# A change to a kernel

A Trainium2 kernel in raw Bass. Each change is traced through the code before it is run; then its result is given, and at the end why.

## The inputs

From the reference program:

~~~python
kernel_name = 'mk_flamingo_gated_d1_seqx_r8_1c1614'
~~~

The reference program's inputs, by name, type and shape:

~~~text
x: float32 [64, 128, 128]
ctx_512: float32 [64, 77, 64]
g_xattn: float32 [1]
g_ffn: float32 [1]
L0_xattn_Wq: float32 [128, 128]
L0_xattn_bq: float32 [128]
L0_xattn_Wk: float32 [64, 128]
L0_xattn_bk: float32 [128]
L0_xattn_Wv: float32 [64, 128]
L0_xattn_bv: float32 [128]
L0_xattn_Wo: float32 [128, 128]
L0_xattn_bo: float32 [128]
L0_ffn_Wg: float32 [128, 8]
L0_ffn_bg: float32 [8]
L0_ffn_W1: float32 [8, 128, 512]
L0_ffn_b1: float32 [8, 512]
L0_ffn_W2: float32 [8, 512, 128]
L0_ffn_b2: float32 [8, 128]
~~~

## The kernel

This version passes the check below. Parts that the changes do not touch are left out, as marked.

~~~python
from contextlib import ExitStack
import concourse.bass as bass
from concourse import mybir
F32 = mybir.dt.float32
F32R = mybir.dt.float32r
BF16 = mybir.dt.bfloat16
I32 = mybir.dt.int32
ALU = mybir.AluOpType
ACT = mybir.ActivationFunctionType
AX = mybir.AxisListType
HEADS = 16
DK = 8
EPS = 1e-5
HI = 64
LK = 78
def at(eng, sem, value):
    if not isinstance(value, int) or value > 0:
        eng.wait_ge(sem, value)
def flamingo(nc, x, ctx_in, g_xattn, g_ffn, Wq, bq, Wk, bk, Wv, bv, Wo, bo, Wg, bg, W1, b1, W2, b2, out):
    B, T, D = x.shape
    KV, DC = ctx_in.shape[1:]
    CB = 4
    QUADS = B // CB
    XB = 8
    LOADS = B // XB
    HALF = HEADS // 2
    RK = KV - HI
    RR = HALF * RK
    CH = 4
    PAIR = 2 * DK
    CT = 2 * PAIR
    SCALE = float(1.0 / (DK ** 0.5))
    E, _, F = W1.shape
    FC = F // 128
    TILE = 256
    SUB = TILE // 128
    TILES = 2 * B * T // TILE + E
    ROWS_DEEP = 4
    RB = 4
    PICKS = 4
# ... lines 41 to 43 left out
    BUNDLE = O_B2 + D
    NORMS = B + 8
    es = ExitStack()
    with es:
        routed = nc.dram_tensor("routed", (TILES * TILE, D + 1), F32, kind="Internal").ap()
        expert_out = nc.dram_tensor("expert_out", (2 * B * T + 2 * TILE, D), F32, kind="Internal").ap()
        def sb(name, shape, dt=F32):
            return es.enter_context(nc.sbuf_tensor(name, shape, dt))
        def ps(name, shape, dt=F32):
            return es.enter_context(nc.psum_tensor(name, shape, dt))
        def sem(name):
            return es.enter_context(nc.semaphore(name))
        ident = sb("ident", [128, 128])
        neg_ident = sb("neg_ident", [128, 128], F32R)
        head16 = sb("head16", [128, HEADS])
# ... lines 59 to 83 left out
        rden = sb("rden", [T, HALF, 2])
        cc = sb("cc", [T, 2, D])
        tT = sb("tT", [128, 3 * T])
        stats1 = sb("stats1", [T, 6])
        stats2 = sb("stats2", [T, 6])
# ... lines 89 to 93 left out
        centred = sb("centred", [T, 2, D])
        xn = sb("xn", [T, 2, 2, D])
        wg = sb("wg", [D, E])
        bg_rows = sb("bg_rows", [T, E])
        rank_e = sb("rank_e", [T, E])
        ones = sb("ones", [T, T], BF16)
        before = sb("before", [T, T], BF16)
        logits = sb("logits", [T, B, E])
        probs = sb("probs", [T, B, E])
        row_stat = sb("row_stat", [T, B])
        top = sb("top", [T, B, 2])
        onehot = sb("onehot", [T, B, 2, E])
        chosen = sb("chosen", [T, B, E], BF16)
        weight = sb("weight", [T, B, 2])
        scan = sb("scan", [T, 2, B, E])
        place = sb("place", [T, B, E])
        slot_f = sb("slot_f", [T, B, 2])
        slots = sb("slots", [T, B, 2], I32)
        ntile = sb("ntile", [T, E])
        ntile_i = sb("ntile_i", [T, E], I32)
        cum = sb("cum", [T, 2, E])
        first_row = sb("first_row", [T, E])
        tile_no = sb("tile_no", [1, TILES])
        reached = sb("reached", [1, TILES, E - 1])
        tile_f = sb("tile_f", [1, TILES])
        tile_expert = sb("tile_expert", [1, TILES], I32)
        empty = sb("empty", [128, 2, SUB, D + 1])
        result_row = sb("result_row", [T, B, 2], I32)
        row_first = sb("row_first", [128, 2, SUB], I32)
        row_now = sb("row_now", [128, 2, SUB], I32)
        slot_now = sb("slot_now", [T, ROWS_DEEP, 2], I32)
        def part(space, start, *dims):
            size = 1
            for d in dims:
                size *= d
            view = space[:, start:start + size]
            if len(dims) == 2:
                return view.rearrange("p (a b) -> p a b", b=dims[1])
            return view.rearrange("p (a b c) -> p a b c", b=dims[1], c=dims[2])
        O_XG = max(2 * BUNDLE + 2 * FC * TILE, PICKS * RB * 2 * D)
        O_YB = O_XG + 2 * SUB * (D + 1)
        O_NROW = O_YB + 2 * SUB * D
        late = sb("late", [128, O_NROW + ROWS_DEEP * 2 * (D + 1)])
        v_pairs = late[:, 0:2 * CB * HALF * CT].rearrange("p (u b j c) -> p u b j c", u=2, b=CB, j=HALF)
        wbuf = part(late, 0, 2, BUNDLE)
        hT = part(late, 2 * BUNDLE, 2, FC, TILE)
        picked = part(late, 0, PICKS, RB, 2 * D)
        xg = part(late, O_XG, 2, SUB, D + 1)
        yb = part(late, O_YB, 2, SUB, D)
        nrow = part(late, O_NROW, ROWS_DEEP, 2, D + 1)
        w1_now = sb("w1_now", [128, 2, F], F32R)
        w1_low_now = sb("w1_low_now", [128, 2, F], F32R)
        xgT = sb("xgT", [128, 2, TILE], F32R)
        xgT_low = sb("xgT_low", [128, 2, TILE], F32R)
        s_ps = ps("s_ps", [T, 4, 512])
        pair_ps = ps("pair_ps", [128, 2, 512])
        av_ps = ps("av_ps", [T, 512])
        misc_ps = ps("misc_ps", [128, 512])
        st_ps = s_ps[:, :, :].rearrange("p (v c) n -> p v c n", v=2)
        const_made = sem("const_made")
        masks_made = sem("masks_made")
        kv_weights_in = sem("kv_weights_in")
        q_weights_in = sem("q_weights_in")
        x_in = sem("x_in")
        ctx_rows_in = [sem(f"ctx_rows_in{u}") for u in range(2)]
        gates_done = sem("gates_done")
        wo_scaled = sem("wo_scaled")
        bo_scaled = sem("bo_scaled")
        ctxT_ps = sem("ctxT_ps")
        ctxT_sb = sem("ctxT_sb")
        copies_done = sem("copies_done")
        k_ps = sem("k_ps")
        kh_done = sem("kh_done")
        k_done = sem("k_done")
        v_pairs_ps = sem("v_pairs_ps")
        v_even_done = sem("v_even_done")
        v_odd_done = sem("v_odd_done")
        v_rest_ps = sem("v_rest_ps")
        v_rest_done = sem("v_rest_done")
        km_done = sem("km_done")
        turn_ps = sem("turn_ps")
        turn_sb = sem("turn_sb")
        proj_ps = sem("proj_ps")
        qh_done = sem("qh_done")
        q_done = sem("q_done")
        s_done = sem("s_done")
        max_done = sem("max_done")
        less_done = sem("less_done")
        exp_done = sem("exp_done")
        ptA_ps = sem("ptA_ps")
        ptB_ps = sem("ptB_ps")
        ptA_sb = sem("ptA_sb")
        ptB_sb = sem("ptB_sb")
        av_done = sem("av_done")
        sums_sb = sem("sums_sb")
        back_ps = sem("back_ps")
        rden_done = sem("rden_done")
        cc_done = sem("cc_done")
        xbo_done = sem("xbo_done")
        x2_done = sem("x2_done")
        logit_done = sem("logit_done")
        stats1_done = sem("stats1_done")
        stats2_done = sem("stats2_done")
        moments1_done = sem("moments1_done")
        moments2_done = sem("moments2_done")
        var_done = sem("var_done")
        rstd_done = sem("rstd_done")
        centred_done = sem("centred_done")
        xn_done = sem("xn_done")
        chain = sem("chain")
        pool_passed = sem("pool_passed")
        dve_passed = sem("dve_passed")
        wg_in = sem("wg_in")
        experts_in = sem("experts_in")
        logits_done = sem("logits_done")
        gate_exp = sem("gate_exp")
        chosen_done = sem("chosen_done")
# ... lines 211 to 234 left out
        FIRST = -CB
        LAST_STEP = B + 5
        ALL_CONSTS = 15
        TURNS = (B - XB) // XB - 1
        CLEAR = TILES // 2 // TURNS
        def steps(eng, step):
            for k in range(FIRST, XB):
                step(k, k % XB, k // XB)
            with eng.Fori(0, TURNS) as i:
                for u in range(XB):
                    step(i * XB + (XB + u), u, i + 1)
            for k in range(B - XB, LAST_STEP):
                step(k, k % XB, k // XB)
        def has(k, lag):
            return not isinstance(k, int) or 0 <= k - lag < B
        def has_turn(k):
            return has(k, 0) or has(k, 3) or has(k, 5)
        def has_norm(k):
            return has(k, -1) or has(k, 4)
        def quad(k, u, turn):
            late_half = u // CB
            return turn * 2 + (1 + late_half), turn + late_half, u % CB
        def has_quad(k):
            return not isinstance(k, int) or 0 <= k // CB + 1 < QUADS
        def half_of(u, lag):
            b = (u - lag) % XB
            return (b // CB) % 2, b % CB
        def tile_steps(eng, step):
            for k in range(4):
                step(k, k % 2)
            with eng.Fori(0, (TILES - 4) // 2) as i:
                for u in range(2):
                    step(i * 2 + (4 + u), u)
            for k in range(TILES, TILES + 2):
                step(k, k % 2)
        def has_tile(k, lag):
            return not isinstance(k, int) or 0 <= k - lag < TILES
        @block.sync
        def _(sp):
            def load_ctx(c, u):
                if c >= 2:
                    sp.wait_ge(ctxT_ps, c - 1)
                src = ctx_in[c * CB:(c + 1) * CB]
                sp.dma_start(ctx_rows[:, u, :, 0:DC], src.rearrange("b p d -> p b d")).then_inc(ctx_rows_in[u], 16)
            def load_x(n):
                at(sp, x_in, 16 * n)
                sp.dma_start(xs[:, n * XB:(n + 1) * XB, :],
                             x[n * XB:(n + 1) * XB].rearrange("b p d -> p b d")).then_inc(x_in, 16)
# ... lines 283 to 301 left out
            def load_tile(i, u):
                if not isinstance(i, int):
                    sp.wait_ge(xgT_ps, i - 1)
                    sp.wait_ge(row_first_done, i - 1)
                sp.dma_start(xg[:, u], routed[bass.ds(i * TILE, TILE), :].rearrange("(p s) d -> p s d", s=SUB)).then_inc(xg_in[u], 16)
# ... lines 307 to 313 left out
            def load_picked(c, u):
                if not isinstance(c, int):
                    sp.wait_ge(res_done, (c - (PICKS - 1)) * RB)
                sp.dma_start(picked[:, u], expert_out[bass.ds(c * (RB * T * 2), RB * T * 2), :].rearrange(
                    "(b t c) d -> t b (c d)", b=RB, c=2)).then_inc(picked_in[u], 16)
# ... lines 319 to 324 left out
        def _(pool):
            made = [0]
            def make(instruction):
                made[0] += 1
                instruction.then_inc(const_made, 1)
                pool.wait_ge(const_made, made[0])
            make(nc.gpsimd.memset(ident[:, :], 0.0))
            make(nc.gpsimd.affine_select(out=ident[:, :], in_=ident[:, :], compare_op=ALU.not_equal, fill=1.0,
                                         base=0, pattern=[[-1, 128]], channel_multiplier=1))
            make(nc.gpsimd.memset(head16[:, :], 1.0))
# ... lines 335 to 343 left out
            def routing_consts(k):
# ... lines 345 to 357 left out
                if k == 3:
                    make(nc.gpsimd.iota(empty[:, :, :, D].bitcast(I32), pattern=[[TILE, 2], [1, SUB]],
                                        base=2 * B * T, channel_multiplier=SUB))
            def step(k, u, turn):
                if has_norm(k):
                    pool.wait_ge(var_done, k + 2)
# ... lines 364 to 368 left out
                if has(k, 0):
                    place_, j = half_of(u, 0)
                    if isinstance(k, int) and k == 0:
                        pool.wait_ge(masks_made, 11)
                    pool.wait_ge(k_done, turn * 2 + (1 + u // CB))
                    at(pool, s_done, 2 * k - 2)
                    nc.gpsimd.tensor_tensor(
# ... lines 376 to 379 left out
                if has_norm(k):
                    first = 0 if has(k, 4) else 1
                    last = 2 if has(k, -1) else 1
                    rows = xs[:, k - 4:k - 3, :] if last == 1 else (
                        xs[:, k + 1:k + 2, :] if first == 1 else xs[:, bass.ds(k - 4, 2, 5), :])
                    at(pool, xn_done, k + 1)
                    nc.gpsimd.sem_inc(pool_passed)
                    nc.gpsimd.tensor_tensor(centred[:, first:last, :], rows,
                                            mean_var[:, k + 1, first:last, 0].unsqueeze(2).broadcast_to([T, last - first, D]),
                                            ALU.subtract).then_inc(centred_done, 1)
                    pool.wait_ge(rstd_done, k + 2)
                    pool.wait_ge(centred_done, k + 2)
                    at(pool, turn_ps, k)
                    nc.gpsimd.sem_inc(pool_passed)
                    nc.gpsimd.tensor_tensor(xn[:, u % 2, first:last, :], centred[:, first:last, :],
                                            rstd[:, k + 1, first:last].unsqueeze(2).broadcast_to([T, last - first, D]),
                                            ALU.mult).then_inc(xn_done, 1)
                if has(k, 1):
# ... lines 398 to 425 left out
        def _(act):
# ... lines 427 to 429 left out
            act.dma_start(wv[DC:DC + 1, :], bv.rearrange("(a n) -> a n", a=1)).then_inc(kv_weights_in, 16)
            act.dma_start(wq[:, :], Wq).then_inc(q_weights_in, 16)
            with nc.allow_non_contiguous_dma("one bias per partition"):
                act.dma_start(bq_col[:, :], bq.rearrange("(p a) -> p a", a=1)).then_inc(q_weights_in, 16)
            act.dma_start(gate[:, 0:1], g_xattn.partition_broadcast(128)).then_inc(gates_done, 16)
            act.dma_start(gate[:, 1:2], g_ffn.partition_broadcast(128)).then_inc(gates_done, 16)
            act.dma_start(wo[:, :], Wo).then_inc(gates_done, 16)
            act.dma_start(bo_rows[:, :], bo.partition_broadcast(T)).then_inc(gates_done, 16)
            act.dma_start(wg[:, :], Wg).then_inc(wg_in, 16)
            act.dma_start(bg_rows[:, :], bg.partition_broadcast(T)).then_inc(wg_in, 16)
            def scale_projection():
                act.wait_ge(gates_done, 64)
                nc.scalar.activation(gate[:, :], gate[:, :], ACT.Tanh).then_inc(gates_done, 1)
                act.wait_ge(gates_done, 65)
                nc.scalar.activation(wo[:, :], wo[:, :], ACT.Copy, scale=gate[:, 0:1]).then_inc(wo_scaled, 1)
                nc.scalar.activation(bo_rows[:, :], bo_rows[:, :], ACT.Copy, scale=gate[:, 0:1]).then_inc(bo_scaled, 1)
                act.wait_ge(const_made, 2)
                nc.scalar.activation(neg_ident[:, :], ident[:, :], ACT.Copy, scale=-1.0).then_inc(wo_scaled, 1)
            def step(k, u, turn):
                def exponentials(x):
                    b = k - 1
                    act.wait_ge(less_done, 2 * b + (x + 1))
                    at(act, ptB_ps, 2 * b + (x - 1))
                    scores = s_ps[:, 2 * x:2 * x + 2, 0:CH * LK].rearrange("q t (r k) -> q t r k", k=LK)
                    nc.scalar.activation(p[:, x, 0:HALF * HI].rearrange("q (t r k) -> q t r k", t=2, k=HI),
                                         scores[:, :, :, 0:HI], ACT.Exp, scale=SCALE)
                    nc.scalar.activation(p[:, x, HALF * HI:HALF * KV].rearrange("q (t r k) -> q t r k", t=2, k=RK),
                                         scores[:, :, :, HI:KV], ACT.Exp, scale=SCALE).then_inc(exp_done, 1)
                def turned(b, x):
                    act.wait_ge(ptA_ps, 2 * b + (x + 1))
                    at(act, av_done, 2 * b + (x - 1))
                    nc.scalar.activation(pt[:, x, 0:CH * T], pair_ps[:, 0, :], ACT.Copy).then_inc(ptA_sb, 1)
                if has_quad(k):
                    c, _, phase = quad(k, u, turn)
                    buf = 1 - u // CB
                    if phase == 0:
                        act.wait_ge(ctxT_ps, c + 1)
                        at(act, copies_done, 2 * c)
                        nc.scalar.activation(ctxT[:, :], misc_ps[0:DC + 1, 0:CB * KV], ACT.Copy).then_inc(ctxT_sb, 1)
                    if phase == 1:
                        act.wait_ge(k_ps, c + 1)
                        at(act, km_done, 4 * c - 4)
                        nc.scalar.activation(kst[:, buf, 0, :], misc_ps[:, 0:CB * KV], ACT.Copy).then_inc(kh_done, 1)
                    if phase == 2:
                        act.wait_ge(v_pairs_ps, c + 1)
                        if isinstance(c, int) and c == 0:
                            act.wait_ge(masks_made, 10)
                        at(act, av_done, 8 * c - 8)
                        nc.scalar.activation(
                            v_pairs[0:HI, buf].rearrange("p b j c -> p (b j) c")[:, :, 0:DK],
                            misc_ps[0:HI, :].rearrange("p (j c) -> p j c", c=2 * DK)[:, :, 0:DK],
                            ACT.Copy).then_inc(v_even_done, 1)
                if has(k, 2):
                    turned(k - 2, 1)
                if has_turn(k):
                    first = 0 if has(k, 0) else (1 if has(k, 3) else 2)
                    last = 3 if has(k, 5) else (2 if has(k, 3) else 1)
                    act.wait_ge(turn_ps, k + 1)
                    nc.scalar.activation(tT[:, first * T:last * T], misc_ps[:, first * T:last * T],
                                         ACT.Copy).then_inc(turn_sb, 1)
                if has(k, 1):
                    exponentials(0)
                if has(k, 2):
                    act.wait_ge(av_done, 2 * k - 2)
                    at(act, back_ps, k - 2)
                    nc.scalar.activation(oT[:, :], av_ps[:, 0:2 * T], ACT.Copy).then_inc(sums_sb, 1)
                if has(k, 0):
                    act.wait_ge(proj_ps, k + 1)
                    at(act, s_done, 2 * k - 2)
                    nc.scalar.activation(qst[:, u % 2, 0, :], misc_ps[:, 0:T], ACT.Identity,
                                         bias=bq_col[:, 0:1]).then_inc(qh_done, 1)
                if has(k, 1):
                    exponentials(1)
                    turned(k - 1, 0)
                if isinstance(k, int):
                    if k == -1:
                        scale_projection()
                    if k == 6:
                        act.wait_ge(const_made, ALL_CONSTS)
                elif u in (2, 6):
                    v = u // 4
                    act.dma_start(routed.rearrange("(i u p s) d -> u p i (s d)", u=2, p=128, s=SUB)[
                                      v, :, bass.ds(turn * CLEAR - CLEAR, CLEAR), :],
                                  empty[:, v].rearrange("p s d -> p (s d)").unsqueeze(1).broadcast_to(
                                      [128, CLEAR, SUB * (D + 1)])).then_inc(cleared, 16)
            steps(act, step)
            act.wait_ge(logits_done, 1)
            nc.scalar.activation(probs[:, :, :], logits[:, :, :], ACT.Exp).then_inc(gate_exp, 1)
            act.wait_ge(experts_in, 16 * (3 + 2 * FC))
            nc.scalar.activation(experts[:, :, 0:F].bitcast(F32R), experts[:, :, 0:F], ACT.Copy).then_inc(w1_split, 1)
            def tile_step(k, u):
                if has_tile(k, 0):
                    act.wait_ge(xgT_ps, k + 1)
                    if has_tile(k, 2):
                        act.wait_ge(h_ps, k - 1)
                    nc.scalar.activation(xgT[:, u, :], misc_ps[:, 0:TILE], ACT.Copy).then_inc(xgT_high, 1)
                if has_tile(k, 1):
                    v = 1 - u
                    act.wait_ge(h_ps, k)
                    act.wait_ge(w2_done, k)
                    if has_tile(k, 3):
                        act.wait_ge(y_ps, k - 2)
                    for c in range(FC):
                        nc.scalar.activation(hT[:, v, c, :], st_ps[:, v, c // 2, (c % 2) * TILE:(c % 2 + 1) * TILE],
                                             ACT.Gelu_apprx_tanh, bias=wbuf[:, v, O_B1 + c:O_B1 + c + 1]).then_inc(h_sb, 1)
            tile_steps(act, tile_step)
            with act.Fori(0, B // RB) as i:
                act.wait_ge(res_done, i * RB + RB)
                act.dma_start(out[bass.ds(i * RB, RB)].rearrange("b p d -> p b d"),
                              xs[:, bass.ds(i * RB, RB), :]).then_inc(res_out, 16)
            act.wait_ge(res_out, 16 * (B // RB))
        @block.vector
        def _(dve):
            nc.vector.memset(ctx_rows[:, :, :, DC:DC + 1], 1.0).then_inc(masks_made, 1)
            nc.vector.memset(zero_eps[:, 0:1], 0.0).then_inc(masks_made, 1)
            nc.vector.memset(zero_eps[:, 1:2], EPS).then_inc(masks_made, 1)
            nc.vector.memset(half_power[:, :], -0.5).then_inc(masks_made, 1)
            nc.vector.memset(moments[:, :, :], 1.0).then_inc(masks_made, 1)
            nc.vector.memset(km[:, :, :, :, :].bitcast(F32), 0.0).then_inc(masks_made, 1)
            nc.vector.memset(v_pairs[:, :, :, :, :], 0.0).then_inc(masks_made, 1)
            nc.vector.memset(v_rest[:, :, :, :, :], 0.0).then_inc(masks_made, 1)
            dve.wait_ge(masks_made, 7)
            pairs = v_pairs.rearrange("p u b j c -> p (u b j) c")
            nc.vector.memset(pairs[0:HI, :, PAIR:PAIR + DK], 1.0).then_inc(masks_made, 1)
            nc.vector.memset(pairs[HI:128, :, PAIR + DK:CT], 1.0).then_inc(masks_made, 1)
            dve.wait_ge(const_made, 5)
            nc.vector.tensor_reduce(headmask[:, :], head16[:, :].rearrange("p (t r) -> p r t", r=CH),
                                    AX.X, ALU.add).then_inc(masks_made, 1)
            dve.wait_ge(const_made, 8)
            dve.wait_ge(masks_made, 8)
            nc.vector.tensor_copy(
                v_rest[:, :, :, :, :].rearrange("p u b x (c s d) -> p (u b x) c s d", s=2, d=PAIR)[:, :, :, 1],
                restmask[:, :].rearrange("p (c d) -> p c d", d=PAIR).unsqueeze(1).broadcast_to(
                    [RR, 2 * CB * 2, CH, PAIR])).then_inc(masks_made, 1)
            def step(k, u, turn):
                def maxima(x):
                    b = k - 1
                    dve.wait_ge(s_done, 2 * b + (x + 1))
                    at(dve, less_done, 2 * b + (x - 1))
                    nc.vector.tensor_reduce(
                        mx[:, x, :],
                        s_ps[:, 2 * x:2 * x + 2, 0:CH * LK].rearrange("q t (r k) -> q t r k", k=LK)[:, :, :, 0:KV],
                        AX.X, ALU.max).then_inc(max_done, 1)
                def turned(b, x):
                    dve.wait_ge(ptB_ps, 2 * b + (x + 1))
                    at(dve, av_done, 2 * b + (x - 1))
                    nc.vector.tensor_copy(pt[0:RR, x, CH * T:(CH + 1) * T], pair_ps[0:RR, 1, 0:T]).then_inc(ptB_sb, 1)
                if has(k, 1):
                    maxima(0)
                if has_quad(k):
                    c, _, phase = quad(k, u, turn)
                    buf = 1 - u // CB
                    if phase == 1:
                        dve.wait_ge(kh_done, c + 1)
                        nc.vector.tensor_tensor(kst[:, buf, 1, :], misc_ps[:, 0:CB * KV], kst[:, buf, 0, :].bitcast(F32),
                                                ALU.subtract).then_inc(k_done, 1)
                    if phase == 2:
                        dve.wait_ge(v_pairs_ps, c + 1)
                        at(dve, av_done, 8 * c - 8)
                        nc.vector.tensor_copy(
                            v_pairs[HI:128, buf].rearrange("p b j c -> p (b j) c")[:, :, DK:2 * DK],
                            misc_ps[HI:128, :].rearrange("p (j c) -> p j c", c=2 * DK)[:, :, DK:2 * DK]).then_inc(v_odd_done, 1)
                    if phase == 3:
                        dve.wait_ge(v_rest_ps, c + 1)
                        nc.vector.tensor_tensor(
                            v_rest[:, buf].rearrange("p b x (c s d) -> p (b x) c s d", s=2, d=PAIR)[:, :, :, 0],
                            misc_ps[0:RR, :].rearrange("p (a c d) -> p a c d", c=CH, d=PAIR),
                            restmask[:, :].rearrange("p (c d) -> p c d", d=PAIR).unsqueeze(1).broadcast_to(
                                [RR, 2 * CB, CH, PAIR]), ALU.mult).then_inc(v_rest_done, 1)
                if has(k, 2):
                    turned(k - 2, 1)
                if has_norm(k):
                    at(dve, var_done, k + 1)
                if has(k, -1):
                    dve.wait_ge(stats1_done, k + 2)
                    nc.vector.sem_inc(dve_passed)
                    nc.vector.bn_aggr(moments[:, 1, :], stats1[:, :]).then_inc(moments1_done, 1)
                if has(k, 4):
                    dve.wait_ge(stats2_done, k - 3)
                    nc.vector.sem_inc(dve_passed)
                    nc.vector.bn_aggr(moments[:, 0, :], stats2[:, :]).then_inc(moments2_done, 1)
                if has_norm(k):
                    if has(k, -1):
                        dve.wait_ge(moments1_done, k + 2)
                    if has(k, 4):
                        dve.wait_ge(moments2_done, k - 3)
                    if isinstance(k, int) and k == -1:
                        dve.wait_ge(masks_made, 4)
                    nc.vector.sem_inc(dve_passed)
                    nc.vector.tensor_tensor(mean_var[:, k + 1, :, :], moments[:, :, :],
                                            zero_eps[:, :].unsqueeze(1).broadcast_to([T, 2, 2]), ALU.add).then_inc(var_done, 1)
                if has(k, 1):
                    maxima(1)
                if has(k, 0):
                    dve.wait_ge(qh_done, k + 1)
                    nc.vector.scalar_tensor_tensor(out=qst[:, u % 2, 1, :], in0=misc_ps[:, 0:T], scalar=bq_col[:, 0:1],
                                                   in1=qst[:, u % 2, 0, :].bitcast(F32), op0=ALU.add,
                                                   op1=ALU.subtract).then_inc(q_done, 1)
                if has(k, 3):
                    b = k - 3
                    dve.wait_ge(proj_ps, k + 1)
                    dve.wait_ge(xbo_done, b + 1)
                    nc.vector.tensor_tensor(xs[:, b, :], misc_ps[:, T:2 * T], xs[:, b, :], ALU.add).then_inc(x2_done, 1)
                if has(k, 5):
                    b = k - 5
                    dve.wait_ge(proj_ps, k + 1)
                    if isinstance(b, int) and b == 0:
                        dve.wait_ge(wg_in, 32)
                    nc.vector.tensor_tensor(logits[:, b, :], misc_ps[:, 2 * T:2 * T + E], bg_rows[:, :],
                                            ALU.add).then_inc(logit_done, 1)
                if has(k, 2):
                    b = k - 2
                    back = av_ps[:, 2 * T:4 * T].rearrange("p (j s h d) -> p j s h d", j=HALF, s=2, d=DK)
                    dve.wait_ge(back_ps, b + 1)
                    nc.vector.reciprocal(rden[:, :, :], back[:, :, 1, :, 0]).then_inc(rden_done, 1)
                    dve.wait_ge(rden_done, b + 1)
                    at(dve, turn_ps, k)
                    nc.vector.tensor_tensor(
                        cc[:, u % 2, :].rearrange("p (j h d) -> p j h d", j=HALF, d=DK), back[:, :, 0],
                        rden[:, :, :].unsqueeze(3).broadcast_to([T, HALF, 2, DK]), ALU.mult).then_inc(cc_done, 1)
                if has(k, -2):
                    if u == XB - 2:
                        dve.wait_ge(x_in, turn * 16 + 32)
                    if has(k, -1):
                        dve.wait_ge(moments1_done, k + 2)
                    nc.vector.sem_inc(dve_passed)
                    nc.vector.bn_stats(stats1[:, :], xs[:, k + 2, :]).then_inc(stats1_done, 1)
                if has(k, 3):
                    dve.wait_ge(x2_done, k - 2)
# ... lines 659 to 662 left out
                if has(k, 1):
                    turned(k - 1, 0)
                if has_quad(k):
                    c, _, phase = quad(k, u, turn)
                    if phase == 0:
                        dve.wait_ge(ctxT_sb, c + 1)
# ... lines 669 to 678 left out
            def link(instruction):
                made[0] += 1
                instruction.then_inc(chain, 1)
                dve.wait_ge(chain, made[0])
# ... lines 683 to 706 left out
            dve.wait_ge(count_done, 2)
            link(nc.vector.tensor_copy(scan[:, 0], pair_ps[:, 0, :].rearrange("p (b e) -> p b e", e=E)))
            a = 0
            step_ = 1
# ... lines 711 to 734 left out
            link(nc.vector.tensor_scalar(first_row[:, :], first_row[:, :], float(TILE), None, ALU.mult))
            link(nc.vector.tensor_tensor(place[:, :, :], scan[:, a], pair_ps[:, 0, :].rearrange("p (b e) -> p b e", e=E),
                                         ALU.subtract))
            link(nc.vector.tensor_tensor(place[:, :, :], place[:, :, :],
                                         pair_ps[:, 1, :].rearrange("p (b e) -> p b e", e=E), ALU.add))
            link(nc.vector.tensor_tensor(place[:, :, :], place[:, :, :],
                                         first_row[:, :].unsqueeze(1).broadcast_to([T, B, E]), ALU.add))
# ... lines 742 to 745 left out
            def dispatch(b, u):
                if not isinstance(b, int):
                    dve.wait_ge(scattered[u], (b - u) * (32 // ROWS_DEEP))
                nc.vector.tensor_scalar(nrow[:, u, :, 0:D], xs[:, b, :].unsqueeze(1).broadcast_to([T, 2, D]),
                                        mean_var[:, b + 5, 0, 0:1], rstd[:, b + 5, 0:1],
                                        ALU.subtract, ALU.mult).then_inc(row_done, 1)
                nc.vector.tensor_copy(nrow[:, u, :, D].bitcast(I32), result_row[:, b, :]).then_inc(row_done, 1)
                nc.vector.tensor_copy(slot_now[:, u, :], slots[:, b, :]).then_inc(row_done, 1)
# ... lines 754 to 775 left out
            def tile_step(k, u):
                if has_tile(k, 0):
                    idx = tile_expert[0:1, k:k + 1] if isinstance(k, int) else tile_expert[0:1, bass.ds(k, 1)]
                    e = dve.value_load(idx, min_val=0, max_val=E - 1)
                    if has_tile(k, 2):
# ... lines 781 to 785 left out
                    dve.wait_ge(xgT_high, k + 1)
                    nc.vector.tensor_tensor(xgT_low[:, u, :], misc_ps[:, 0:TILE], xgT[:, u, :].bitcast(F32),
                                            ALU.subtract).then_inc(xgT_sb, 1)
                if has_tile(k, 2):
# ... lines 790 to 793 left out
                    dve.wait_ge(y_ps, k - 1)
                    nc.vector.tensor_tensor(yb[:, u], pair_ps[:, u, 0:TILE].rearrange("p (s d) -> p s d", s=SUB),
                                            wbuf[:, u, O_B2:BUNDLE].unsqueeze(1).broadcast_to([128, SUB, D]), ALU.add).then_inc(y_done, 1)
                if has_tile(k, 0):
# ... lines 798 to 807 left out
            with dve.Fori(0, B // RB // PICKS) as i:
                for u in range(PICKS):
                    c = i * PICKS + u
                    dve.wait_ge(picked_in[u], i * 16 + 16)
                    for w in range(2):
                        done = res_chain if w == 0 else res_done
                        for j in range(RB):
                            b = c * RB + j
                            if w == 1:
                                dve.wait_ge(res_chain, b + 1)
                            nc.vector.scalar_tensor_tensor(
                                out=xs[:, b, :], in0=picked[:, u, j, w * D:(w + 1) * D], scalar=weight[:, b, w:w + 1],
                                in1=xs[:, b, :], op0=ALU.mult, op1=ALU.add).then_inc(done, 1)
        @block.tensor
        def _(pe):
            def projections_read(k):
                if has(k, 5):
                    pe.wait_ge(logit_done, k - 4)
                elif has(k, 3):
                    pe.wait_ge(x2_done, k - 2)
                else:
                    pe.wait_ge(q_done, k + 1)
            def quad_read(k, u, turn):
                c, _, phase = quad(k, u, turn)
                if phase == 0:
                    pe.wait_ge(ctxT_sb, c + 1)
                if phase == 1:
                    pe.wait_ge(k_done, c + 1)
                if phase == 2:
                    pe.wait_ge(v_even_done, c + 1)
                    pe.wait_ge(v_odd_done, c + 1)
                if phase == 3:
                    pe.wait_ge(v_rest_done, c + 1)
            def step(k, u, turn):
                def scores():
# ... lines 843 to 847 left out
                    for n, (qpart, kpart) in enumerate(((0, 0), (1, 0), (0, 1))):
                        for t in range(4):
                            rows = slice(32 * t, 32 * t + 32)
                            last = nc.tensor.matmul(s_ps[:, t, 0:CH * LK], qst[rows, v, qpart, :],
                                                    km[rows, v, kpart].rearrange("p r k -> p (r k)"),
                                                    start=(n == 0), stop=(n == 2))
                            if n == 2 and t % 2 == 1:
                                last.then_inc(s_done, 1)
                def less_maxima(x):
                    b = k - 1
                    pe.wait_ge(max_done, 2 * b + (x + 1))
                    if isinstance(b, int) and b == 0:
                        pe.wait_ge(wo_scaled, 2)
                    for t in range(2):
                        last = nc.tensor.matmul(
                            s_ps[:, 2 * x + t, 0:CH * LK], neg_ident[:, :],
                            mx[:, x, t * CH:(t + 1) * CH].unsqueeze(2).broadcast_to([T, CH, LK]),
                            start=False, stop=True, skip_group_check=True)
                    last.then_inc(less_done, 1)
                def turn_weights(b, x):
                    pe.wait_ge(exp_done, 2 * b + (x + 1))
                    at(pe, ptA_sb, 2 * b + x)
                    for c in range(CH):
                        last = nc.tensor.transpose(pair_ps[:, 0, c * T:(c + 1) * T], p[:, x, c * T:(c + 1) * T],
                                                   ident[:, :])
                    last.then_inc(ptA_ps, 1)
                    at(pe, ptB_sb, 2 * b + x)
                    nc.tensor.transpose(pair_ps[0:RR, 1, 0:T], p[:, x, 4 * T:4 * T + RR], ident[:, :]).then_inc(ptB_ps, 1)
                def weighted(x):
                    b = k - 2
                    buf, j = half_of(u, 2)
                    if x == 0:
                        at(pe, cc_done, b)
                    pe.wait_ge(ptA_sb, 2 * b + (x + 1))
                    pe.wait_ge(ptB_sb, 2 * b + (x + 1))
                    nc.tensor.matmul(av_ps[:, x * T:(x + 1) * T], v_rest[:, buf, j, x, :], pt[0:RR, x, 4 * T:5 * T],
                                     start=True, stop=False, skip_group_check=True)
                    for c in range(CH):
                        last = nc.tensor.matmul(av_ps[c * CT:(c + 1) * CT, x * T:(x + 1) * T],
                                                v_pairs[:, buf, j, x * CH + c, :], pt[:, x, c * T:(c + 1) * T],
                                                start=False, stop=True, skip_group_check=True)
                    last.then_inc(av_done, 1)
                if has_quad(k):
                    c, pair, phase = quad(k, u, turn)
                    buf = 1 - u // CB
                    if not isinstance(k, int) or k >= 1:
                        projections_read(k - 1)
                    elif k > FIRST:
                        quad_read(k - 1, (u - 1) % XB, -1)
                    if phase == 0:
                        pe.wait_ge(ctx_rows_in[buf], pair * 16 + 16)
                        for j in range(CB):
                            last = nc.tensor.transpose(misc_ps[0:DC + 1, j * KV:(j + 1) * KV], ctx_rows[:, buf, j, :],
                                                       ident[0:KV, 0:KV])
                        last.then_inc(ctxT_ps, 1)
                    if phase == 1:
                        if isinstance(k, int) and k < 0:
                            pe.wait_ge(kv_weights_in, 64)
                        nc.tensor.matmul(misc_ps[:, 0:CB * KV], wk[:, :], ctxT[:, :], start=True, stop=True).then_inc(k_ps, 1)
                    if phase == 2:
                        pe.wait_ge(copies_done, 2 * c + 2)
                        for j in range(CB):
                            last = nc.tensor.matmul(
                                misc_ps[:, j * D:(j + 1) * D],
                                ctx_pairs[:, j, :], wv[:, :],
                                start=True, stop=True)
                        last.then_inc(v_pairs_ps, 1)
                    if phase == 3:
                        for j in range(CB):
                            last = nc.tensor.matmul(
                                misc_ps[0:RR, j * D:(j + 1) * D],
                                ctx_rest[:, j, :], wv[:, :],
                                start=True, stop=True)
                        last.then_inc(v_rest_ps, 1)
                if has(k, 1):
                    scores()
                if has(k, 2):
                    turn_weights(k - 2, 1)
                    weighted(0)
                if has_turn(k):
                    if has_quad(k):
                        quad_read(k, u, turn)
                    else:
                        projections_read(k - 1)
                    if has(k, 0) or has(k, 5):
                        pe.wait_ge(xn_done, k + 1)
                    if has(k, 0):
                        last = nc.tensor.transpose(misc_ps[:, 0:T], xn[:, (u - 1) % 2, 1, :], ident[:, :])
                    if has(k, 3):
                        pe.wait_ge(cc_done, k - 2)
                        last = nc.tensor.transpose(misc_ps[:, T:2 * T], cc[:, (u - 1) % 2, :], ident[:, :])
                    if has(k, 5):
                        last = nc.tensor.transpose(misc_ps[:, 2 * T:3 * T], xn[:, (u - 1) % 2, 0, :], ident[:, :])
                    last.then_inc(turn_ps, 1)
                if has(k, 1):
                    less_maxima(0)
                if has(k, 2):
                    weighted(1)
                if has_turn(k):
                    pe.wait_ge(turn_sb, k + 1)
                    if has(k, 0):
                        if isinstance(k, int) and k == 0:
                            pe.wait_ge(q_weights_in, 32)
                        last = nc.tensor.matmul(misc_ps[:, 0:T], wq[:, :], tT[:, 0:T], start=True, stop=True)
                    if has(k, 3):
                        last = nc.tensor.matmul(misc_ps[:, T:2 * T], tT[:, T:2 * T], wo[:, :], start=True, stop=True)
                    if has(k, 5):
                        if isinstance(k, int) and k == 5:
                            pe.wait_ge(wg_in, 32)
                        last = nc.tensor.matmul(misc_ps[:, 2 * T:2 * T + E], tT[:, 2 * T:3 * T], wg[:, :],
                                                start=True, stop=True)
                    last.then_inc(proj_ps, 1)
                if has(k, 1):
                    less_maxima(1)
                if has(k, 2):
                    pe.wait_ge(sums_sb, k - 1)
                    for x in range(2):
                        last = nc.tensor.transpose(av_ps[:, (2 + x) * T:(3 + x) * T], oT[:, x * T:(x + 1) * T], ident[:, :])
                    last.then_inc(back_ps, 1)
                if has(k, 1):
                    turn_weights(k - 1, 0)
            pe.wait_ge(const_made, 2)
            pe.wait_ge(masks_made, 12)
            steps(pe, step)
            pe.wait_ge(chosen_done, 1)
            pe.wait_ge(ptA_sb, 2 * B)
            pe.wait_ge(ptB_sb, 2 * B)
            rows = chosen[:, :, :].rearrange("p b e -> p (b e)")
            nc.tensor.matmul(pair_ps[:, 0, :], ones[:, :], rows, start=True, stop=True).then_inc(count_done, 1)
            nc.tensor.matmul(pair_ps[:, 1, :], before[:, :], rows, start=True, stop=True).then_inc(count_done, 1)
            def tile_step(k, u):
                if has_tile(k, 0):
                    pe.wait_ge(xg_in[u], (k // 2) * 16 + 16 if isinstance(k, int) else (k - u) * 8 + 16)
                    at(pe, xgT_sb, k)
                    for s_ in range(SUB):
                        last = nc.tensor.transpose(misc_ps[:, s_ * 128:(s_ + 1) * 128], xg[:, u, s_, 0:D], ident[:, :])
                    last.then_inc(xgT_ps, 1)
                if has_tile(k, 1):
                    v = 1 - u
                    pe.wait_ge(xgT_sb, k)
                    pe.wait_ge(w1_done, 2 * k)
                    if has_tile(k, 3):
                        pe.wait_ge(h_sb, (k - 2) * FC)
                    for c in range(FC):
                        dst = st_ps[:, v, c // 2, (c % 2) * TILE:(c % 2 + 1) * TILE]
                        high = w1_now[:, v, c * 128:(c + 1) * 128]
                        low = w1_low_now[:, v, c * 128:(c + 1) * 128]
                        nc.tensor.matmul(dst, high, xgT[:, v, :], start=True, stop=False)
                        nc.tensor.matmul(dst, low, xgT[:, v, :], start=False, stop=False)
                        last = nc.tensor.matmul(dst, high, xgT_low[:, v, :], start=False, stop=True)
                    last.then_inc(h_ps, 1)
                if has_tile(k, 2):
                    pe.wait_ge(h_sb, (k - 1) * FC)
                    pe.wait_ge(w2_done, k - 1)
                    if has_tile(k, 4):
                        pe.wait_ge(y_done, k - 3)
                    for s_ in range(SUB):
                        for c in range(FC):
                            last = nc.tensor.matmul(pair_ps[:, u, s_ * D:(s_ + 1) * D],
                                                    hT[:, u, c, s_ * 128:(s_ + 1) * 128],
                                                    wbuf[:, u, O_W2 + c * D:O_W2 + (c + 1) * D],
# ... lines 1009 to 1012 left out
_INS = ['x', 'ctx_512', 'g_xattn', 'g_ffn', 'L0_xattn_Wq', 'L0_xattn_bq', 'L0_xattn_Wk', 'L0_xattn_bk', 'L0_xattn_Wv',
        'L0_xattn_bv', 'L0_xattn_Wo', 'L0_xattn_bo', 'L0_ffn_Wg', 'L0_ffn_bg', 'L0_ffn_W1', 'L0_ffn_b1', 'L0_ffn_W2',
        'L0_ffn_b2']
def kernel(**inputs):
# ... lines 1017 to 1022 left out
    for name in _INS:
        a = _np.ascontiguousarray(inputs[name])
        arrays[f"in_{name}"] = a
        args.append(nc.dram_tensor(f"in_{name}", a.shape, _mybir.dt.from_np(a.dtype), kind="ExternalInput").ap())
    shape = inputs["x"].shape
    args.append(nc.dram_tensor("out_x", shape, _mybir.dt.float32, kind="ExternalOutput").ap())
# ... lines 1029 to 1031 left out
~~~

## The check

Each version is built for the chip and then run in the instruction-level simulator with its race detector on. The run must end, and the outputs must be finite and agree with the reference within bounds. A version can fail by a data race, a semaphore race, a deadlock, NaN or inf, wrong values, a read of memory that it has not written, or a refusal by the build. The simulator fills memory that was never written with NaN and refuses most reads of bytes that still belong to an earlier tile.

## Change 1, to the kernel above

~~~diff
--- before.py
+++ after.py
@@ -149,6 +149,7 @@
         pair_ps = ps("pair_ps", [128, 2, 512])
         av_ps = ps("av_ps", [T, 512])
         misc_ps = ps("misc_ps", [128, 512])
+        turned_rows = pair_ps[:, 1, T:4 * T]
         st_ps = s_ps[:, :, :].rearrange("p (v c) n -> p v c n", v=2)
         const_made = sem("const_made")
         masks_made = sem("masks_made")
@@ -485,7 +486,7 @@
                     first = 0 if has(k, 0) else (1 if has(k, 3) else 2)
                     last = 3 if has(k, 5) else (2 if has(k, 3) else 1)
                     act.wait_ge(turn_ps, k + 1)
-                    nc.scalar.activation(tT[:, first * T:last * T], misc_ps[:, first * T:last * T],
+                    nc.scalar.activation(tT[:, first * T:last * T], turned_rows[:, first * T:last * T],
                                          ACT.Copy).then_inc(turn_sb, 1)
                 if has(k, 1):
                     exponentials(0)
@@ -925,25 +926,25 @@
                     turn_weights(k - 2, 1)
                     weighted(0)
                 if has_turn(k):
-                    if has_quad(k):
-                        quad_read(k, u, turn)
-                    else:
-                        projections_read(k - 1)
                     if has(k, 0) or has(k, 5):
                         pe.wait_ge(xn_done, k + 1)
                     if has(k, 0):
-                        last = nc.tensor.transpose(misc_ps[:, 0:T], xn[:, (u - 1) % 2, 1, :], ident[:, :])
+                        last = nc.tensor.transpose(turned_rows[:, 0:T], xn[:, (u - 1) % 2, 1, :], ident[:, :])
                     if has(k, 3):
                         pe.wait_ge(cc_done, k - 2)
-                        last = nc.tensor.transpose(misc_ps[:, T:2 * T], cc[:, (u - 1) % 2, :], ident[:, :])
+                        last = nc.tensor.transpose(turned_rows[:, T:2 * T], cc[:, (u - 1) % 2, :], ident[:, :])
                     if has(k, 5):
-                        last = nc.tensor.transpose(misc_ps[:, 2 * T:3 * T], xn[:, (u - 1) % 2, 0, :], ident[:, :])
+                        last = nc.tensor.transpose(turned_rows[:, 2 * T:3 * T], xn[:, (u - 1) % 2, 0, :], ident[:, :])
                     last.then_inc(turn_ps, 1)
                 if has(k, 1):
                     less_maxima(0)
                 if has(k, 2):
                     weighted(1)
                 if has_turn(k):
+                    if has_quad(k):
+                        quad_read(k, u, turn)
+                    else:
+                        projections_read(k - 1)
                     pe.wait_ge(turn_sb, k + 1)
                     if has(k, 0):
                         if isinstance(k, int) and k == 0:
~~~

### Trace

1. Hunks, in order.
 - Hunk 1 adds `turned_rows = pair_ps[:, 1, T:4 * T]`, a view of the second `pair_ps` bank.
 - Hunk 2 makes ScalarE's copy into `tT` read `turned_rows` rather than `misc_ps`.
 - Hunk 3 sends the three per-step transposes (`turn_ps`) into `turned_rows`. It also moves `quad_read` / `projections_read(k - 1)` from before those transposes to just before the `turn_sb` wait.

2. Shape and space. `av_ps[:, 2 * T:4 * T]` inside 512 columns fits T = 128, as does the 128-wide `ident`. `turned_rows` is then columns 128..511 of `pair_ps[:, 1, :]`, 384 fp32, inside one 2 KiB bank. It is a view, so no PSUM is added. The transposes are fp32 into fp32 PSUM and ScalarE may read PSUM, so the operands are legal. Each slice is transposed before `turn_ps` rises. `first`/`last` in the copy select 0, 1 or 2 exactly as the `has(k, 0)`, `has(k, 3)`, `has(k, 5)` branches write: at k = 0 only columns 0..127 of the view, at k = 5 all three. No unwritten byte is read.

3. Does the moved wait leave `misc_ps` exposed? Its next writers after the quad work are the projection matmuls, such as `nc.tensor.matmul(misc_ps[:, 0:T], wq[:, :], ...)`. The relocated `quad_read(k, u, turn)` stands in front of them. At k = 2, phase 2, it waits for `v_even_done` and `v_odd_done`, the two readers of `misc_ps`. At a step without a quad, `projections_read(k - 1)` is in the same place. `misc_ps` remains covered.

4. Can the later wait close a cycle? At k = 2, `v_odd_done` comes from VectorE's step 2 after `maxima(0)`, which needs only `s_done` from `scores()`, earlier on TensorE. `v_even_done` comes from ScalarE before its `turn_ps` wait. Neither needs the projections of this step, so there is no cycle here.

5. Who else uses `pair_ps` bank 1? `turn_weights(b, x)` writes `pair_ps[0:RR, 1, 0:T]` and increments `ptB_ps`. VectorE's `turned` reads it: `nc.vector.tensor_copy(pt[0:RR, x, CH * T:(CH + 1) * T], pair_ps[0:RR, 1, 0:T]).then_inc(ptB_sb, 1)`. The columns are disjoint from `turned_rows`, 0..127 against 128..511, but bank and partitions are shared. The Trainium skill's PSUM page says TensorE writing and VectorE reading one bank × quadrant at once is a collision, disjoint columns included. Bank order is therefore required.

6. Trip k = 2, the first with `has(k, 2)`. TensorE runs `turn_weights(0, 1)`: it waits for `ptB_sb` >= 1, transposes into bank 1, and `ptB_ps` becomes 2. Then `weighted(0)` with b = 0 waits for `ptA_sb` >= 1 and `ptB_sb` >= 1, both about x = 0. After its matmuls, the turn block waits only for `xn_done` >= 3 and transposes into `turned_rows[:, 0:T]`. VectorE's `turned(0, 1)` begins on `ptB_ps` >= 2 and raises `ptB_sb` to 2. Is anything waiting for that 2 before the new write?

7. `xn_done` >= 3 is the norm of step 1 (step -1 gives 1), produced by GpSimd from `centred` and `rstd`; the VectorE result it rests on, `var_done` of step 1, precedes VectorE's step 2. It cannot imply `turned(0, 1)`. The first wait for `ptB_sb` >= 2 on TensorE is `turn_weights(1, 0)` at the end of step 2, after the write. TensorE may write bank 1 while VectorE reads it.

8. Middle trip, k = 20. `turn_weights(18, 1)` leaves `ptB_ps` at 38, and VectorE's read gives `ptB_sb` = 38. TensorE has waited for `ptB_sb` >= 37, `cc_done` >= 18, `xn_done` >= 21 and again `cc_done` >= 18. The value 18 of `cc_done` is from VectorE's step 19 (b = 17), before the step-20 read. The removed early `quad_read` would not order it either, since VectorE does its quad phase before `turned(k - 2, 1)`. The gap recurs in each such step. At the last overlap, k = B + 1, the xn wait is absent and `cc_done` >= B - 1 again belongs to VectorE's previous step.

9. ScalarE's new read adds a second pair. It waits on `turn_ps` >= k + 1, which says nothing about VectorE's `turned(k - 2, 1)` on the same bank. The skill counts a ScalarE read with a VectorE read as a collision also. In the other direction, `pe.wait_ge(turn_sb, k + 1)` precedes `turn_weights(k - 1, 0)`, so ScalarE's read is finished before bank 1's next TensorE write.

10. After the steps, the count matmuls into `pair_ps[:, 1, :]` follow TensorE's own last `turn_sb` wait and `ptB_sb` >= 2 * B, so they are ordered. The bodies left out (`scores`, parts of `step`) contain no printed TensorE wait between the two bank-1 transposes; that stretch is printed whole.

11. Weighing: semaphore counts, values and progress hold up. The bank-1 accesses of TensorE and VectorE from k = 2 have no ordering between them, on every schedule. The forecast is a race report for a PSUM bank conflict, met before any value check.

Verdict before the run: it fails with a data race (chance of passing: 6 in 100).

### Result

The version failed with a data race.

~~~text
PsumBankConflict: PSUM bank conflict (core 0): DVE READ(pair_ps) and the earlier PE WRITE(pair_ps) both use PSUM bank 5, partitions 0-31, and nothing orders them: the earlier instruction is PE instruction #70 and engine DVE is only synchronized with PE instructions through #64.
Prior Instruction I-4364 :  PE Matmult wait:S[xn_done]>=3 out=[dt.float32@pair_ps_set+640:[[1024, 128], [1, 128]]] in=[dt.float32@ident_set:[[128, 128], [1, 128]], dt.float32@xn_set+384:[[512, 128], [1, 128]]] start_tensor_calc=True stop_tensor_calc=True is_transpose=True tile_size=(128, 128) tile_position=(0, 0)  update:S[turn_ps]++1
Current Instruction I-1980 : DVE TensorCopy wait:S[ptB_ps]>=2 out=[dt.float32@pt_set+1152:[[1280, 104], [1, 128]]] in=[dt.float32@pair_ps_set+512:[[1024, 104], [1, 128]]]  update:S[ptB_sb]++1
~~~

## Trying a fix

Steps 6 and 7 found it: PE's #70, the transpose behind `xn_done` >= 3, and VectorE's copy behind `ptB_ps` >= 2 share bank 5. TensorE needs `ptB_sb` >= 2 * k - 2 before `turned_rows` is written; that also orders the ScalarE read of step 9.

~~~diff
--- before.py
+++ after.py
@@ -927,4 +927,6 @@
                     weighted(0)
                 if has_turn(k):
+                    if has(k, 2):
+                        pe.wait_ge(ptB_sb, 2 * k - 2)
                     if has(k, 0) or has(k, 5):
                         pe.wait_ge(xn_done, k + 1)
~~~

At k = 2 the count is 2, exactly `turned(0, 1)`; at k = B + 1 it is 2 * B. ScalarE's read follows through `turn_ps`. The new risk is a cycle, but `turned(k - 2, 1)` needs only `ptB_ps`, raised earlier in the step, old `av_done` counts, and quad work already issued. The next `ptB_sb` increment needs a later transpose. What remains is a conflict in left-out lines, which seems unlikely. Chance of passing: 90 in 100.

The patched version passed the check.

The race is gone and the run ends with right values; the patched version was not run on a chip. The patch cures the fault and gives up the overlap of VectorE's copy with the transposes. In phases 1 to 3, from k = 2, it also holds the transposes behind VectorE's quad work of the step again, which stands before the copy. The forecast's "needs only" is too narrow: `maxima(0)` also stands before the copy, with `s_done` and `less_done`. In phase 1 the copy also follows `kh_done`, behind ScalarE's wait for `km_done`, whose increments are in lines left out. Untested: moving the transposes behind `weighted(1)`, which waits for the same count.

## Why change 1 failed

The deciding rule, from the Trainium skill's PSUM page, is that accesses by two engines to one bank × quadrant must be ordered, disjoint columns included.

Before the change the per-step transposes wrote `misc_ps`, and bank 1's own transposes stood behind `at(pe, ptB_sb, 2 * b + x)`.

A chip would be at risk too: where the accesses overlap, the page gives `PSUM_COLLISION` and wrong read data.

The trace in hindsight. The forecast before the first run was right, and steps 6 and 7 decided it.

Step 8 is false in "the xn wait is absent" at k = B + 1. `has(k, 5)` tests B - 4, which is in range, so TensorE waits for `xn_done` >= B + 2. That comes from the norm of step B and still does not order the copy. Its reason about the removed `quad_read` is false at k = 20 too: that is phase 0, where `quad_read` waits for ScalarE's `ctxT_sb` and VectorE's quad work comes after `turned(k - 2, 1)`. ScalarE's copy into `ctxT` does not wait for that read, so the conclusion holds.

Step 7 is false in its last claim, that the first TensorE wait for `ptB_sb` >= 2 is in `turn_weights(1, 0)`. `weighted(1)` of step 2 has b = 0 and x = 1 and waits for `ptB_sb` >= 2 earlier. That wait still follows the transpose into `turned_rows`, so the race stands.

Step 4 is false in "which needs only `s_done`". At k = 2, `maxima(0)` also waits for `less_done` >= 1, given in step 1, so there is still no cycle.

Step 9's second pair, ScalarE's read against VectorE's, is ordered in the patched version because the new `ptB_sb` wait precedes `turn_ps`. The pass of that version also supports steps 3 and 4 on `misc_ps` and progress.

To carry over. When a PSUM result moves into unused columns of a bank that another engine reads or writes in the same quadrant, check that each of that engine's accesses is ordered before or after the new ones, by a wait or through a chain of waits, since disjoint columns do not separate accesses within a bank × quadrant.
